# A change to a kernel

A Trainium2 kernel in raw Bass. Each change is traced through the code before it is run; then its result is given, and at the end why.

## The inputs

The reference program's inputs, by name, type and shape:

~~~text
x: float32 [625, 512]
src: int32 [10000]
dst: int32 [10000]
edge_attr_64: float32 [10000, 64]
edge_weight: float32 [10000]
node_vec1: float32 [625, 1]
L0_gnn_W_e: float32 [8, 512, 64]
L0_gnn_W_r: float32 [8, 512, 64]
L0_gnn_a: float32 [8, 320]
L0_ffn_w_gate: float32 [1408, 512]
L0_ffn_w_up: float32 [1408, 512]
L0_ffn_w_down: float32 [512, 1408]
L1_gnn_Wm: float32 [512, 256]
L1_gnn_bm: float32 [256]
L1_gnn_W1: float32 [512, 128]
L1_gnn_b1: float32 [128]
L1_gnn_gamma: float32 [128]
L1_gnn_beta: float32 [128]
L1_gnn_W2: float32 [128, 512]
L1_gnn_b2: float32 [512]
L1_ffn_gate_w: float32 [512, 8]
L1_ffn_W1: float32 [8, 512, 64]
L1_ffn_W2: float32 [8, 64, 512]
L1_ffn_W3: float32 [8, 512, 64]
L2_gnn_Ws: float32 [3, 576, 512]
L2_gnn_bs: float32 [3, 512]
L2_gnn_gammas: float32 [3, 512]
L2_gnn_betas: float32 [3, 512]
L2_ffn_Wg: float32 [512, 8]
L2_ffn_W1: float32 [8, 512, 64]
L2_ffn_b1: float32 [8, 64]
L2_ffn_W2: float32 [8, 64, 512]
L2_ffn_b2: float32 [8, 512]
L3_gnn_f_w1: float32 [64, 16]
L3_gnn_f_b1: float32 [16]
L3_gnn_f_w2: float32 [16, 16]
L3_gnn_f_b2: float32 [16]
L3_gnn_s1_w: float32 [4, 16, 512]
L3_gnn_s1_b: float32 [4, 512]
L3_gnn_b1_w: float32 [4, 16, 512]
L3_gnn_b1_b: float32 [4, 512]
L3_gnn_wq: float32 [4, 512, 512]
L3_gnn_bq: float32 [4, 512]
L3_gnn_wk: float32 [4, 512, 512]
L3_gnn_bk: float32 [4, 512]
L3_gnn_wv: float32 [4, 512, 512]
L3_gnn_bv: float32 [4, 512]
L3_gnn_wo: float32 [4, 512, 512]
L3_gnn_bo: float32 [4, 512]
L3_gnn_s2_w: float32 [4, 16, 512]
L3_gnn_s2_b: float32 [4, 512]
L3_gnn_b2_w: float32 [4, 16, 512]
L3_gnn_b2_b: float32 [4, 512]
L3_gnn_m_w1: float32 [4, 512, 512]
L3_gnn_m_b1: float32 [4, 512]
L3_gnn_m_w2: float32 [4, 512, 512]
L3_gnn_m_b2: float32 [4, 512]
L3_ffn_gate_w: float32 [8, 512]
L3_ffn_biases: float32 [8]
L3_ffn_w1: float32 [8, 512, 1024]
L3_ffn_w3: float32 [8, 512, 1024]
L3_ffn_w2: float32 [8, 1024, 512]
L3_ffn_sw1: float32 [512, 1024]
L3_ffn_sw3: float32 [512, 1024]
L3_ffn_sw2: float32 [1024, 512]
~~~

## The kernel

This version passes the check below. Parts that the changes do not touch are left out, as marked.

~~~python
from contextlib import ExitStack, contextmanager
import numpy as np
import concourse.bass as bass
from concourse import mybir
F32, F32R, BF16, I16, I32, U32 = (mybir.dt.float32, mybir.dt.float32r, mybir.dt.bfloat16,
                                  mybir.dt.int16, mybir.dt.int32, mybir.dt.uint32)
ALU, ACT, AX = mybir.AluOpType, mybir.ActivationFunctionType, mybir.AxisListType
N, E, D = 625, 10000, 512
P, NT = 125, 5
ET = E // P
K4 = D // 128
HEADS0, DH0 = 8, 64
# ... lines 13 to 16 left out
BANK = 512
MAIN, TAIL = BANK, N - BANK
MAGIC = 12582912.0
STEP = 16
# ... lines 21 to 27 stand in the diff
C_END = C_SEL + D
R_BM, R_B1, R_G1, R_BE1, R_B2, R_G2, R_BE2, R_FB1 = 0, 256, 384, 512, 640, 1152, 2688, 4224
R_END = 4736
class Tally:
    def __init__(self, engine):
        self.engine, self.count, self.turn, self.per, self.base = engine, {}, None, {}, {}
    def add(self, sem, n=1):
        self.count[sem.name] = self.count.get(sem.name, 0) + n
        return self.now(sem)
    def now(self, sem):
        c = self.count.get(sem.name, 0)
        if self.turn is None:
            return c
        return self.turn * self.per.get(sem.name, 0) + c
    @contextmanager
    def loop(self, turn, trips, loops, name):
        per = loops[name].get(self.engine, {})
        self.turn, self.per, before = turn, per, dict(self.count)
        yield
        grew = {k: c - before.get(k, 0) for k, c in self.count.items() if c != before.get(k, 0)}
        for k, c in grew.items():
            self.count[k] += (trips - 1) * c
# ... lines 50 to 55 stand in the diff
        "act": {"diff_ready": 4},
        "dve": {"vector_step": 20, "onehot_used": 16, "gathered_0": 32, "gathered_1": 32, "abs_ready":
# ... lines 58 to 74 left out
    "block": {
# ... lines 76 to 78 left out
        "act": {"filled_T0": 5, "filled_T1": 5, "filled_N0": 8, "filled_N1": 7, "negmax_ready": 20,
               "filled_W0": 33, "filled_W1": 33, "modw_in": 64, "mod2_in": 64, "sums_ready": 3},
        "dve": {"vector_step": 65, "rstd_ready": 10, "y_ready": 10, "filled_T0": 5, "filled_T1": 5,
               "filled_N0": 8, "filled_N1": 7, "exp_ready": 20, "filled_W0": 33, "filled_W1": 33,
               "attn_rows_free": 1, "mlp_rows_free": 1, "mod_rounded": 2, "br_in": 16, "bias_added":
# ... lines 84 to 96 stand in the diff
}
TWO_PI = (6.28125, 2029.0 / 2 ** 20, 2.0 * np.pi - 6.28125 - 2029.0 / 2 ** 20)
WIDTHS = (D, D, 1408 - 2 * D)
SMALLS = 8
# ... lines 101 to 106 stand in the diff
    def __init__(self, ap, filled, taken):
        self.ap, self.filled, self.taken = ap, filled, taken
class Slots:
    def __init__(self, slots, tally):
        self.slots, self.tally, self.turn = slots, tally, {"T": 0, "W": 0, "N": 0}
    def next(self, kind):
        s = self.slots[kind][self.turn[kind] % 2]
        self.turn[kind] += 1
        first = self.tally.turn is None and self.tally.count.get(s.filled.name, 0) == 0
        before = None if first else self.tally.now(s.filled)
        return s, self.tally.add(s.filled), before
    def skip(self, **kinds):
        for kind, n in kinds.items():
            for _ in range(n):
                self.next(kind)
    def align(self):
        self.turn = {"T": 0, "W": 0, "N": 0}
def program(nc, a, out, loops):
    ctx = ExitStack()
    def sb(name, shape, dt=F32):
        return ctx.enter_context(nc.sbuf_tensor(name, shape, dt))
    def passing(name, shape, dt=F32):
        with nc.sbuf_tensor(name, shape, dt) as t:
            return t
    def sem(name):
# ... lines 132 to 144 stand in the diff
        EA1 = passing("EA1", [128, N])
        CONDR = sb("CONDR", [128, N], F32R)
        EA2 = sb("EA2", [128, N])
        MODW = sb("MODW", [128, 4, D])
        BR = sb("BR", [128, 3, D])
        CS = sb("CS", [128, C_END])
# ... lines 151 to 154 left out
        ONES = sb("ONES", [128, 128])
# ... lines 156 to 160 left out
        SM = sb("SM", [P, 64])
        DEN = sb("DEN", [P, 2, 4, NT])
        LG = sb("LG", [P, NT, 8])
        M8 = sb("M8", [P, NT, 8])
        I8 = sb("I8", [P, NT, 8], U32)
# ... lines 166 to 174 stand in the diff
        HM = sb("HM", [P, 2, 4, HEADS0])
        UV = sb("UV", [128, K4, 16])
        WG = sb("WG", [128, 3, K4, 8])
# ... lines 178 to 180 left out
        EB = sb("EB", [P, ET], BF16)
        HT_, XL_, PT_, KT_, V_, PR_ = 0, 2500, 5060, 8185, 10745, 13305
# ... lines 183 to 192 stand in the diff
                n *= s
            words = n if dt in (F32, I32, U32) else (n + 1) // 2
            v = AR[0:parts, at:at + words]
# ... lines 196 to 222 left out
        ZB = view(PR_ + 2500, P, BANK, dt=BF16)
        KEYT = view(HT_ + 2048, ET, P)
        ER = [view(PR_ + 256 * b, P, 4, 64) for b in range(4)]
        ERR = [view(PR_ + 1024 + 256 * b, P, 4, 64) for b in range(2)]
# ... lines 227 to 234 stand in the diff
        TSC = [view(PT_ + 5000 * b, P, N * HEADS0) for b in range(2)]
# ... lines 236 to 253 left out
        ID = CS[:, C_ID:C_ID + 128]
# ... lines 255 to 257 left out
        PS = ctx.enter_context(nc.psum_tensor("PS", [128, 8 * BANK], F32))
        slots = {}
        for kind, at, size in (("T", 0, BANK), ("W", 2 * BANK, 2 * BANK), ("N", 6 * BANK, BANK)):
# ... lines 261 to 264 left out
        def tail_of(c):
            at = 7 * BANK + TAIL * c if c < 4 else 6 * BANK
# ... lines 267 to 270 left out
        loaded = [sem("weights_in_0"), sem("weights_in_1")]
        rows_in, edge_in = sem("rows_in"), [sem(f"edge_in_{b}") for b in range(4)]
        modw_in, br_in, mod2_in, br2_in, noise_in = map(sem, ("modw_in", "br_in", "mod2_in", "br2_in", "noise_in"))
        weights_used = sem("weights_used")
# ... lines 275 to 284 left out
        graph_filled, graph_taken = sem("graph_filled"), sem("graph_taken")
# ... lines 286 to 298 left out
        layer_ready = sem("layer_ready")
# ... lines 300 to 312 stand in the diff
            sp.dma_start(X[0:P, :, :], a["x"].rearrange("(t p) d -> p t d", p=P)).then_inc(x_in, 16)
            sp.dma_start(CS[:, :], a["consts"]).then_inc(consts_in, 16)
            batch = [0]
            def load(mats):
                k = batch[0]
                batch[0] += 1
                if k >= 2:
                    sp.wait_ge(weights_used, k - 1)
                for dst, src in mats:
                    sp.dma_start(dst, src).then_inc(loaded[k % 2], 16)
                    landed[k % 2] += 16
            def mat(s, j, name, at=None):
                src = a[name] if at is None else a[name][at]
# ... lines 326 to 328 left out
            sp.wait_ge(clear_row_ready, 1)
            for t in range(NT):
                dst = pair_scores[N * P * t:N * P * (t + 1), :].rearrange("(p q) h -> p (q h)", p=P)
                for half in range(2):
                    sp.dma_start(dst[:, 2500 * half:2500 * (half + 1)], ZROW).then_inc(cleared, 16)
            sp.wait_ge(cleared, 16 * 2 * NT)
# ... lines 335 to 341 left out
            for t in range(1, NT):
                if t == 1:
                    sp.wait_ge(graph_taken, 3)
                if t >= 2:
                    sp.wait_ge(exp_ready, 1 + HEADS0 * (t - 1))
                src = pair_scores[N * P * t:N * P * (t + 1), :].rearrange("(p q) h -> p (q h)", p=P)
                sp.dma_start(TSC[t % 2], src).then_inc(pairs_in[t % 2], 16)
            load([mat(1, 0, "gate", 2), mat(1, 1, "up", 2), mat(1, 2, "down", 2)])
            sp.dma_start(ROWS, bcast(a["rows"], 0, R_END, P)).then_inc(rows_in, 16)
# ... lines 351 to 363 left out
            def mlp_rows(i):
                for r in range(4):
                    sp.dma_start(MODW[32 * r:32 * r + 17, 2:4, :], a["modw"][bass.ds(i, 1), :, 2:4, :]
# ... lines 367 to 372 stand in the diff
                attn_rows(i)
                sp.wait_ge(weights_used, i * 2 + k0 - 1)
                for j in range(3):
                    sp.dma_start(WR[:, 1, j, :], a["qkv"][bass.ds(i * 3 + j, 1)].rearrange(
                        "a p n -> (a p) n")).then_inc(loaded[1], 16)
                sp.wait_ge(mlp_rows_free, i + 1)
                mlp_rows(i)
                sp.wait_ge(weights_used, i * 2 + k0)
                for j in range(3):
                    sp.dma_start(WR[:, 0, j, :], a["omm"][bass.ds(i * 3 + j, 1)].rearrange(
                        "a p n -> (a p) n")).then_inc(loaded[0], 16)
# ... lines 384 to 406 stand in the diff
            psum = Slots(slots, n)
            mm = nc.tensor.matmul
            def fill(kind):
                s, _, before = psum.next(kind)
                if before is not None:
                    pe.wait_ge(s.taken, before)
                return s
            def weights(s, mats):
                pe.wait_ge(loaded[s], n.add(loaded[s], 16 * mats))
            def weights_done():
                pe.drain().then_inc(weights_used, 1)
# ... lines 418 to 423 left out
            def narrow(s, cols, pairs):
                for k, (lhs, rhs) in enumerate(pairs):
                    last = mm(s.ap[0:P, 0:cols], lhs, rhs, start=(k == 0), stop=(k == len(pairs) - 1))
                last.then_inc(s.filled, 1)
            def tile(t):
                return slice(P * t, P * (t + 1))
            def transpose_y():
                for t in range(NT):
                    s = fill("T")
                    pe.wait_ge(y_ready, n.add(y_ready))
                    for c in range(K4):
                        last = nc.tensor.transpose(s.ap[:, P * c:P * (c + 1)],
                                                   Y[0:P, t, 128 * c:128 * (c + 1)], ID[0:P, 0:P])
                    last.then_inc(s.filled, 1)
                all_taken("T")
            def all_taken(kinds):
                for kind in kinds:
                    for s in slots[kind]:
                        pe.wait_ge(s.taken, n.now(s.filled))
# ... lines 443 to 446 left out
            def logits(xs, w):
                s = fill("N")
                for t in range(NT):
                    terms = [(x, k) for x in xs for k in range(K4)]
                    for j, (x, k) in enumerate(terms):
                        last = mm(s.ap[0:P, 8 * t:8 * t + 8], x[:, k, tile(t)], w[:, k, :],
                                  start=(j == 0), stop=(j == len(terms) - 1))
                last.then_inc(s.filled, 1)
# ... lines 455 to 557 left out
            def transposed(k):
                s = fill("W")
                pe.wait_ge(weights_summed, n.add(weights_summed))
                for c in range(NT):
                    last = nc.tensor.transpose(s.ap[0:P, 128 * c:128 * c + P], SP0[k % 4][:, tile(c)],
                                               ID[0:P, 0:P])
                last.then_inc(s.filled, 1)
                return s, n.now(s.filled)
# ... lines 566 to 706 left out
            with pe.Fori(0, BLOCKS) as i, n.loop(i, BLOCKS, loops, "block"):
# ... lines 708 to 725 left out
                for h in range(HEADS3):
# ... lines 727 to 731 left out
                    moved = []
# ... lines 733 to 740 left out
                    def weights_of(k):
                        pe.wait_ge(moved[k][0].taken, moved[k][1])
# ... lines 743 to 746 left out
                pe.wait_ge(mod_split, n.add(mod_split))
# ... lines 748 to 755 left out
                all_taken("W")
                for t in range(NT):
                    s = fill("N")
                    narrow(s, D, [(HT[:, k, tile(t)], wm(0, 2)[:, k, :]) for k in range(K4)])
# ... lines 760 to 800 stand in the diff
            psum = Slots(slots, n)
            fn = nc.scalar.activation
            def take(kind):
                s, k, _ = psum.next(kind)
                act.wait_ge(s.filled, k)
                return s
            def tile(t):
                return slice(P * t, P * (t + 1))
            act.dma_start(ISRC[:, :], a["src_p"].bitcast(U32)).then_inc(index_in, 16)
            act.dma_start(IDST[:, :], a["dst_p"].bitcast(U32)).then_inc(index_in, 16)
            act.dma_start(FS[:, 7, :], a["edge_weight"]).then_inc(index_in, 16)
            act.dma_start(MODW[:, :, :], bcast(a["arow"], 0, 4 * D, 128).rearrange(
                "p (a b) -> p a b", a=4)).then_inc(arow_in, 16)
            act.dma_start(BR[:, 0, :], bcast(a["arow"], 4 * D, D, 128)).then_inc(arow_in, 16)
# ... lines 815 to 822 left out
            def transpose_y():
                for t in range(NT):
                    s = take("T")
                    fn(XT[:, :, tile(t)], s.ap[:, 0:4 * P].rearrange("p (c n) -> p c n", c=K4), ACT.Copy)\
                        .then_inc(s.taken, 1)
# ... lines 828 to 863 left out
            with act.Fori(0, TURNS) as i, n.loop(i, TURNS, loops, "weight"):
                done = 0
# ... lines 866 to 894 left out
            done = [0]
# ... lines 896 to 963 left out
            for u in range(3):
                n.add(loaded[(u + 1) % 2], 48)
                ahead = quantized(u + 1) if u < 2 else iter(())
# ... lines 967 to 1026 left out
            with act.Fori(0, BLOCKS) as i, n.loop(i, BLOCKS, loops, "block"):
# ... lines 1028 to 1045 left out
                for h in range(HEADS3):
# ... lines 1047 to 1060 left out
                    fn(XT[:, h, :], s.ap[:, 0:N], ACT.Copy).then_inc(s.taken, 1)
                psum.skip(N=NT, W=NT)
                transpose_y()
                for m in range(K4):
                    s = take("W")
                    fn(HT[:, m, :], s.ap[:, 0:N], ACT.Relu,
# ... lines 1067 to 1108 stand in the diff
            g = nc.gpsimd
            g.memset(ONES[:, :], 1.0).then_inc(start_done, 1)
            g.memset(TWOS[:, :], 2.0).then_inc(start_done, 1)
            g.memset(HALF[:, :], -0.5).then_inc(start_done, 1)
            g.memset(COMB[:, :, :], 1.0).then_inc(start_done, 1)
            g.memset(EA2[:, :], 0.0).then_inc(start_done, 1)
            g.iota(IOTA[:, :], pattern=[[1, N]], base=0, channel_multiplier=0).then_inc(start_done, 1)
# ... lines 1116 to 1128 left out
            def gather(m, b):
                g.tensor_copy(IDS[:, 2 * b:2 * b + 1], ISRC[:, bass.ds(m, 1)]).then_inc(pool_step, 1)
# ... lines 1131 to 1133 left out
                for k, dst in enumerate((HS[b], HD[b])):
                    g.indirect_dma_start(
                        out=dst, out_offset=None, in_=hr_rows,
                        in_offset=bass.IndirectOffsetOnAxis(ap=IDS[:, 2 * b + k:2 * b + k + 1], axis=0))\
# ... lines 1138 to 1169 left out
            ahead = signed(0)
            for k in range(NT * HEADS0):
# ... lines 1172 to 1174 left out
                if k % 3 == 2 and k >= 5:
                    next(ahead, None)
            for _ in ahead:
                pass
            inverse_roots([NT - 1])
# ... lines 1180 to 1185 stand in the diff
            inverse_roots()
            for l in range(3):
# ... lines 1188 to 1198 left out
            with pool.Fori(0, BLOCKS) as i, n.loop(i, BLOCKS, loops, "block"):
                add_bias(br_in, 1)
                inverse_roots()
# ... lines 1202 to 1207 stand in the diff
            psum = Slots(slots, n)
            v = nc.vector
            def take(kind):
                s, k, _ = psum.next(kind)
                dve.wait_ge(s.filled, k)
                return s
            def step(ins):
                ins.then_inc(vector_step, 1)
                dve.wait_ge(vector_step, n.add(vector_step))
# ... lines 1217 to 1222 left out
            def tile(t):
                return slice(P * t, P * (t + 1))
# ... lines 1225 to 1241 left out
            def add_to_stream(t, s, scalar=None, dst=X):
                if scalar is None:
                    v.tensor_tensor(dst[0:P, t, :], s.ap[0:P, :], dst[0:P, t, :], ALU.add)\
                     .then_inc(s.taken, 1)
                else:
                    v.scalar_tensor_tensor(dst[0:P, t, :], s.ap[0:P, :], scalar, dst[0:P, t, :],
                                           ALU.mult, ALU.add).then_inc(s.taken, 1)
                dve.wait_ge(s.taken, n.now(s.filled))
# ... lines 1250 to 1481 left out
            def shares(first):
                step(v.tensor_copy(TW[:, :, 3:5], I8[:, :, 0:2]))
                numbers = CS[0:P, C_I8:C_I8 + 8].unsqueeze(1).broadcast_to([P, NT, 8])
                for r, z in enumerate((M8, LG)):
                    step(v.tensor_tensor(z[:, :, :], numbers, TW[:, :, 3 + r:4 + r].broadcast_to([P, NT, 8]),
                                         ALU.is_equal))
                    share = TW[:, :, first + r:first + r + 1].broadcast_to([P, NT, 8])
                    step(v.tensor_tensor(z[:, :, :], z[:, :, :], share, ALU.mult))
                return v.tensor_tensor(COMB[:, :, 0:8], M8[:, :, :], LG[:, :, :], ALU.add)
            def logits():
                s = take("N")
                v.tensor_copy(LG[:, :, :], s.ap[0:P, 0:8 * NT].rearrange("p (t e) -> p t e", t=NT))\
                 .then_inc(s.taken, 1)
                dve.wait_ge(s.taken, n.now(s.filled))
# ... lines 1496 to 1601 left out
            with dve.Fori(0, BLOCKS) as i, n.loop(i, BLOCKS, loops, "block"):
# ... lines 1603 to 1625 left out
                for h in range(HEADS3):
# ... lines 1627 to 1639 left out
                    else:
                        step(v.reciprocal(DEN[:, h % 2, 3, :], DEN[:, h % 2, 3, :]))
                        for t in range(NT):
                            v.tensor_scalar(probs[:, t, :], probs[:, t, :], DEN[:, h % 2, 3, t:t + 1],
                                            None, ALU.mult).then_inc(last_prob_ready, 1)
# ... lines 1645 to 1663 left out
            dve.wait_ge(rstd_ready, n.add(rstd_ready, NT))
            def joined(t):
# ... lines 1666 to 1685 stand in the diff
                step(v.max(M8[:, t, :], LG[:, t, :]))
            step(v.tensor_copy(TW[:, :, 0:2], M8[:, :, 0:2]))
            v.tensor_copy(SM[:, 4:5], SM[:, 3:4]).then_inc(negmax_ready, 1)
            step(v.tensor_tensor(LG[:, :, :], LG[:, :, :], BI[:, :].unsqueeze(1).broadcast_to([P, NT, 8]),
# ... lines 1690 to 1695 stand in the diff
            step(v.tensor_tensor(TW[:, :, 2], TW[:, :, 0], TW[:, :, 1], ALU.add))
# ... lines 1697 to 1725 stand in the diff
def padded(w, rows, cols):
    out = np.zeros((rows, cols), w.dtype)
# ... lines 1728 to 1802 left out
~~~

## The check

Each version is built for the chip and then run in the instruction-level simulator with its race detector on. The run must end, and the outputs must be finite and agree with the reference within bounds. A version can fail by a data race, a semaphore race, a deadlock, NaN or inf, wrong values, a read of memory that it has not written, or a refusal by the build. The simulator fills memory that was never written with NaN and refuses most reads of bytes that still belong to an earlier tile.

## Change 1, to the kernel above

~~~diff
--- before.py
+++ after.py
@@ -21,7 +21,14 @@
 TURNS = ET // STEP
 GATHERS_A, GATHERS_B = 4, 12
 AHEAD = 4
-UNITS = 18
+EXPERTS = 8
+ROWS_A_SLOT = 128
+SPARE = 9
+SLOTS_X = EXPERTS + SPARE
+SHARED_0, ROUTED_0 = 0, NT
+SHARED_1 = NT + 2 * SLOTS_X
+LAST_UNIT = SHARED_1 + NT
+RING = 14
 HOTS = 4
 ROWLEN = D + 2 * HEADS0
 C_ID, C_TRI, C_I8, C_FREQ, C_SHIFT, C_FRAC, C_DUMP, C_SEL = 0, 128, 253, 261, 262, 263, 264, 265
@@ -50,6 +57,7 @@
         wrong = grew != {k: v for k, v in per.items() if v}
         self.turn, self.per = None, {}
         assert not wrong, (name, self.engine, grew)
+SLOT_LOADS = (0, 2, 6, 11, SLOTS_X)
 LOOPS = {
     "count": {
         "pe": {"onehot_ready": 16},
@@ -84,13 +92,6 @@
                10},
         "pool": {"var_ready": 10, "y_ready": 10, "br_in": 16, "br2_in": 16},
     },
-    "expert": {
-        "pe": {"filled_T0": 5, "filled_T1": 5, "filled_N0": 15, "filled_N1": 15, "split_ready": 6},
-        "act": {"filled_T0": 5, "filled_T1": 5, "filled_N0": 15, "filled_N1": 15, "weights_in_0": 48,
-               "weights_in_1": 48},
-        "dve": {"filled_T0": 5, "filled_T1": 5, "filled_N0": 15, "filled_N1": 15, "hi_ready": 10,
-               "rounded": 6},
-    },
     "abs": {
         "act": {"diff_ready": 2},
     },
@@ -101,6 +102,33 @@
 def groups_of(u):
     return ([(j, c, WIDTHS[u]) for j in range(2) for c in range(K4)]
             + [(2, c, D) for c in range(WIDTHS[u] // 128)])
+def unit_of(s, u):
+    return ROUTED_0 + 2 * s + u
+def is_shared(k):
+    return k < ROUTED_0 or k >= SHARED_1
+def matrix_of(k, j):
+    if k < ROUTED_0:
+        return j
+    if k >= SHARED_1:
+        return 3 + 6 * SLOTS_X + j
+    return 3 + 3 * (k - ROUTED_0) + j
+def last_unit_of(m):
+    if m < 3:
+        return ROUTED_0 - 1
+    return min(ROUTED_0 + (m - 3) // 3, LAST_UNIT - 1)
+def rows_of(k):
+    return P if is_shared(k) else ROWS_A_SLOT
+def slot_moved_after(k):
+    s, odd = divmod(k - (ROUTED_0 - 1), 2)
+    return s if not odd and 0 <= s < SLOTS_X else None
+def moved_before(k):
+    return sum(ROUTED_0 - 1 + 2 * s < k for s in range(SLOTS_X))
+def sum_of(k):
+    if k < ROUTED_0:
+        return k
+    if k >= SHARED_1:
+        return NT + SLOTS_X + k - SHARED_1
+    return NT + (k - ROUTED_0) // 2
 def bcast(row, at, n, parts):
     return row[bass.ds(at, n)].partition_broadcast(parts)
 class Slot:
@@ -132,13 +160,14 @@
         return ctx.enter_context(nc.semaphore(name))
     hr_rows = nc.dram_tensor("hr_rows", [N, ROWLEN], F32, kind="Internal").ap()
     pair_scores = nc.dram_tensor("pair_scores", [N * N + 128, HEADS0], F32, kind="Internal").ap()
+    x_slots = nc.dram_tensor("x_slots", [ROWS_A_SLOT * SLOTS_X, D], F32, kind="Internal").ap()
+    y_slots = nc.dram_tensor("y_slots", [ROWS_A_SLOT * SLOTS_X, D], F32, kind="Internal").ap()
     with ctx:
         X = sb("X", [128, NT, D])
-        Y = passing("Y", [128, NT, D])
-        HTL = sb("HTL", [128, NT * D], F32R)[:, 0:K4 * N].rearrange("p (c n) -> p c n", c=K4)
-        XT = passing("XT", [128, K4, N])
-        XTH = sb("XTH", [128, K4, N], F32R)
+        Y = sb("Y", [128, NT, D])
+        XT = sb("XT", [128, K4, N])
         WR = sb("WR", [128, 2, 3, K4 * D])
+        XG = passing("XG", [128, SLOTS_X, D])
         CNT = sb("CNT", [P, NT, N])
         MASK = sb("MASK", [P, NT, N], BF16)
         G = sb("G", [P, NT, N])
@@ -166,9 +195,11 @@
         TW = sb("TW", [P, NT, 6])
         COMB = sb("COMB", [P, NT, 9])
         ISRC = sb("ISRC", [P, ET], U32)
-        IDST = sb("IDST", [P, ET], U32)
+        IDST_ROWS = sb("IDST", [128, ET], U32)
+        IDST = IDST_ROWS[0:P, :]
         SIDX = sb("SIDX", [P, ET], U32)
-        FS = sb("FS", [P, 9, ET])
+        FS_ROWS = sb("FS", [128, 9 * ET])
+        FS = FS_ROWS[0:P, :].rearrange("p (r e) -> p r e", r=9)
         IDS = sb("IDS", [P, 3 * AHEAD], U32)
         TS = sb("TS", [P, AHEAD, HEADS0])
         SUMS = sb("SUMS", [P, 2, HEADS0])
@@ -183,10 +214,7 @@
         AR = passing("AR", [128, PR_ + R_END])
         with nc.sbuf_tensor("AR_blocks", [128, PR_ + NT * N], F32):
             MODR = passing("MODR", [128, 2, D], F32R)
-        WHI = sb("WHI", [128, 3, K4, D], F32R)
-        WLO = sb("WLO", [128, 3, K4, D], F32R)
-        XTL = sb("XTL", [128, K4, N], F32R)
-        HTH = sb("HTH", [128, K4, N], F32R)
+        ctx.enter_context(nc.sbuf_tensor("AR_rest", [128, PR_ + R_END], F32))
         def view(at, parts, *shape, dt=F32):
             n = 1
             for s in shape:
@@ -227,8 +255,24 @@
         S1 = [view(PR_ + 3524 + 256 * b, P, 4, 128, dt=BF16) for b in range(2)]
         S2 = [view(PR_ + 4036 + 132 * b, P, 4, 66, dt=BF16) for b in range(2)]
         GF = G[:, :, :].rearrange("p a b -> p (a b)")
-        HID = CNT[:, :, :].rearrange("p a b -> p (a b)")[:, 0:NT * D].rearrange(
-            "p (t c) -> p t c", t=NT)
+        RING_W = [WR[:, 1 - h, j, :] for h in range(2) for j in range(3)] + [
+            AR[:, K4 * D * r:K4 * D * (r + 1)] for r in range(RING - 6)]
+        HID = [AR[:, K4 * D * (RING - 6) + D * b:K4 * D * (RING - 6) + D * (b + 1)] for b in range(2)]
+        XGT = [MODW[:, b, :].rearrange("p (c n) -> p c n", c=K4) for b in range(2)]
+        HTX = [MODW[:, 2 + b, :].rearrange("p (c n) -> p c n", c=K4) for b in range(2)]
+        YO = [BR[:, b, :] for b in range(2)]
+        GB = [XG[0:P, j, :] for j in range(2 * NT)]
+        ABOVE = FS_ROWS[0:P, 0:P]
+        BELOW8 = FS_ROWS[:, 128:192].rearrange("p (a b) -> p a b", a=EXPERTS)
+        SLOT_NO, PART = FS_ROWS[:, 192:192 + SPARE], FS_ROWS[:, 204:205]
+        OVER, OVER_AT, OVER_END, JUMP, HOME = (FS_ROWS[:, 208 + 8 * i:216 + 8 * i] for i in range(5))
+        GRID = FS_ROWS[:, 256:256 + 8 * SPARE].rearrange("p (s e) -> p s e", e=EXPERTS)
+        PLACE, PLACE0, PLACE1 = (FS_ROWS[0:P, 336 + 40 * i:376 + 40 * i].rearrange(
+            "p (t e) -> p t e", t=NT) for i in range(3))
+        SEAT = FS_ROWS[0:P, 456:456 + 2 * NT]
+        OWNER = FS_ROWS[:, 468:468 + SPARE]
+        PIDX = ISRC[:, 0:2 * NT]
+        WIDX = IDST_ROWS[:, 0:2 * SPARE].rearrange("p (u s) -> p u s", u=2)
         KROW = GF[:, 0:20 * P].rearrange("p (m e) -> p m e", e=P)
         HRN = CNT[:, :, :].rearrange("p a b -> p (a b)")[:, 0:NT * ROWLEN].rearrange(
             "p (t c) -> p t c", t=NT)
@@ -300,13 +344,27 @@
         attn_rows_free, mlp_rows_free = sem("attn_rows_free"), sem("mlp_rows_free")
         cond_rounded, cond_split = sem("cond_rounded"), sem("cond_split")
         mod_rounded, mod_split = sem("mod_rounded"), sem("mod_split")
-        hi_ready, rounded, split_ready = sem("hi_ready"), sem("rounded"), sem("split_ready")
+        ring_in = [sem(f"expert_weights_in_{r}") for r in range(RING)]
+        gate_filled, gate_taken = sem("gate_filled"), sem("gate_taken")
+        up_filled, hidden_ready = sem("up_filled"), sem("hidden_ready")
+        turned, turned_taken, unit_done = sem("turned"), sem("turned_taken"), sem("unit_done")
+        sum_added, sum_copied = sem("sum_added"), sem("sum_copied")
+        slots_zeroed, slots_written = sem("slots_zeroed"), sem("slots_written")
+        slots_in = [sem(f"slots_in_{b}") for b in range(4)]
+        slots_out = [sem(f"slots_out_{b}") for b in range(2)]
+        tables_ready, picks_ready, ranks_ready = sem("tables_ready"), sem("picks_ready"), sem("ranks_ready")
+        ranks_taken = sem("ranks_taken")
+        seats_ready, owners_ready = sem("seats_ready"), sem("owners_ready")
+        arena_free, routed_in = sem("arena_free"), sem("routed_in")
         normed_before = []
         landed = [0, 0]
         emb_ready, sin_ready = sem("emb_ready"), sem("sin_ready")
         out_ready, out_done = sem("out_ready"), sem("out_done")
-        def store_x(eng):
-            eng.drain().then_inc(out_ready, 1)
+        def room_for(eng, m):
+            of = m - RING
+            done = last_unit_of(of) + 1
+            j = of % 3
+            eng.wait_ge((gate_filled, up_filled, unit_done)[j], done)
         block = ctx.enter_context(nc.Block())
         def loads(sp):
             n = Tally("sp")
@@ -367,6 +425,12 @@
                                  .rearrange("a p b n -> (a p) b n")).then_inc(mod2_in, 16)
                 sp.dma_start(BR[0:P, 2, :], bcast(a["brow"], i * 3 * D + 2 * D, D, P)).then_inc(br2_in, 16)
             sp.dma_start(EMN, bcast(a["noise"], 0, N, 64)).then_inc(noise_in, 16)
+            sp.wait_ge(mod_split, 1)
+            for q in range(4):
+                sp.dma_start(x_slots[512 * q:512 * (q + 1), :].rearrange("(p s) d -> p s d", p=128),
+                             MODW[:, :, :]).then_inc(slots_zeroed, 16)
+            sp.dma_start(x_slots[2048:2048 + 128, :], MODW[:, 0, :]).then_inc(slots_zeroed, 16)
+            sp.wait_ge(slots_zeroed, 16 * 5)
             k0 = batch[0]
             with sp.Fori(0, BLOCKS) as i:
                 sp.wait_ge(attn_rows_free, i + 1)
@@ -384,23 +448,50 @@
             for s in range(2):
                 landed[s] += 48 * BLOCKS
             k1 = k0 + 2 * BLOCKS
-            def unit_weights(i, u):
+            def matrix(m):
+                if m == 0:
+                    sp.wait_ge(weights_used, k1 - 1)
+                elif m == 3:
+                    sp.wait_ge(weights_used, k1)
+                elif m == 6:
+                    sp.wait_ge(arena_free, 1)
+                elif m >= RING:
+                    room_for(sp, m)
+                return ring_in[m % RING]
+            def shared_weights(u):
                 for j, x in enumerate(("x_a", "x_b", "x_c")):
-                    src = a[x][bass.ds(i * 2 + u, 1)].rearrange("a p n -> (a p) n")
-                    sp.dma_start(WR[:, 1 - u, j, :], src).then_inc(loaded[1 - u], 16)
-            for u in range(2):
-                sp.wait_ge(weights_used, k1 + u - 1)
-                unit_weights(0, u)
-            with sp.Fori(1, UNITS // 2) as i:
+                    m = matrix_of((SHARED_0, SHARED_1)[u], j)
+                    landed_in = matrix(m)
+                    sp.dma_start(RING_W[m % RING], a[x][2 * EXPERTS + u]).then_inc(landed_in, 16)
+            def expert_weights(e, u):
+                for j, x in enumerate(("x_a", "x_b", "x_c")):
+                    m = matrix_of(unit_of(e, u), j)
+                    landed_in = matrix(m)
+                    sp.dma_start(RING_W[m % RING], a[x][2 * e + u]).then_inc(landed_in, 16)
+            def slot_rows(b):
+                lo, hi = SLOT_LOADS[b], SLOT_LOADS[b + 1]
+                sp.dma_start(XG[:, lo:hi, :], x_slots[ROWS_A_SLOT * lo:ROWS_A_SLOT * hi, :].rearrange(
+                    "(s p) d -> p s d", p=ROWS_A_SLOT)).then_inc(slots_in[b], 16)
+            shared_weights(0)
+            expert_weights(0, 0)
+            expert_weights(0, 1)
+            expert_weights(1, 0)
+            sp.wait_ge(slots_written, 16 * 2 * NT)
+            sp.wait_ge(owners_ready, 1)
+            for b in range(4):
+                slot_rows(b)
+            expert_weights(1, 1)
+            for e in range(2, EXPERTS):
                 for u in range(2):
-                    sp.wait_ge(split_ready, i * 6 + 3 * u - 3)
-                    unit_weights(i, u)
+                    expert_weights(e, u)
+            shared_weights(1)
         @block.sync
         def _(sp):
             loads(sp)
-            sp.wait_ge(out_ready, 1)
-            sp.dma_start(out.rearrange("(t p) d -> p t d", p=P), X[0:P, :, :]).then_inc(out_done, 16)
-            sp.wait_ge(out_done, 16)
+            for t in range(NT):
+                sp.wait_ge(out_ready, t + 1)
+                sp.dma_start(out[P * t:P * (t + 1), :], X[0:P, t, :]).then_inc(out_done, 16)
+            sp.wait_ge(out_done, 16 * NT)
         @block.tensor
         def _(pe):
             n = Tally("pe")
@@ -760,41 +851,97 @@
                 weights_done()
                 psum.align()
             transpose_y()
-            logits([XTH[:, :, :].bitcast(F32), XTL[:, :, :].bitcast(F32)], WG[:, 2])
+            logits([XT], WG[:, 2])
             psum.align()
-            def product(t, high, low, j):
-                s = fill("N")
-                narrow(s, D, [(x[:, k, tile(t)], w[:, j, k, :]) for k in range(K4)
-                              for x, w in ((high, WHI), (low, WHI), (high, WLO))])
-                return s, n.now(s.filled)
-            def unit():
-                pe.wait_ge(split_ready, n.add(split_ready))
+            def bank(b, rows, cols=D):
+                return PS[0:rows, BANK * b:BANK * b + cols]
+            def moving(k, j):
+                m = matrix_of(k, j)
+                if not is_shared(k) or k in (SHARED_0, SHARED_1):
+                    pe.wait_ge(ring_in[m % RING], 16 * (m // RING + 1))
+                return RING_W[m % RING].rearrange("p (c n) -> p c n", c=K4)
+            def stationary(k, c):
+                if is_shared(k):
+                    return XT[:, c, tile((k - SHARED_0) if k < ROUTED_0 else (k - SHARED_1))]
+                return XGT[(k - ROUTED_0) // 2 % 2][:, c, :]
+            def gate(k):
+                w = moving(k, 0)
+                if k >= 2:
+                    pe.wait_ge(gate_taken, k - 1)
+                if not is_shared(k) and (k - ROUTED_0) % 2 == 0:
+                    pe.wait_ge(turned_taken, k + moved_before(k))
+                for c in range(K4):
+                    last = mm(bank(2 + k % 2, rows_of(k)), stationary(k, c), w[:, c, :],
+                              start=(c == 0), stop=(c == K4 - 1))
+                last.then_inc(gate_filled, 1)
+            def up(k):
+                w = moving(k, 1)
+                if k >= 2:
+                    pe.wait_ge(hidden_ready, k - 1)
+                for c in range(K4):
+                    last = mm(bank(4 + k % 2, rows_of(k)), stationary(k, c), w[:, c, :],
+                              start=(c == 0), stop=(c == K4 - 1))
+                last.then_inc(up_filled, 1)
+            def turn(n, src, rows):
+                if n >= 2:
+                    pe.wait_ge(turned_taken, n - 1)
+                for c in range(K4):
+                    last = nc.tensor.transpose(PS[:, BANK * (n % 2) + rows * c:BANK * (n % 2) + rows * (c + 1)],
+                                               src[0:rows, 128 * c:128 * (c + 1)], ID[0:rows, 0:rows])
+                last.then_inc(turned, 1)
+            def down(k):
+                w = moving(k, 2)
+                pe.wait_ge(turned_taken, k + 1 + moved_before(k + 1))
+                u = 0 if is_shared(k) else (k - ROUTED_0) % 2
+                n, rows = sum_of(k), rows_of(k)
+                if u == 0 and n == 1:
+                    pe.wait_ge(ranks_taken, 1)
+                if u == 0 and n >= 2:
+                    before = n - 2
+                    if before < NT:
+                        pe.wait_ge(sum_added, before + 1)
+                    elif before < NT + SLOTS_X:
+                        pe.wait_ge(sum_copied, before - NT + 1)
+                    else:
+                        pe.wait_ge(sum_added, before - SLOTS_X + 1)
+                for c in range(K4):
+                    last = mm(bank(6 + n % 2, rows), HTX[k % 2][:, c, 0:rows], w[:, c, :],
+                              start=(u == 0 and c == 0),
+                              stop=((is_shared(k) or u == 1) and c == K4 - 1))
+                last.then_inc(unit_done, 1)
+            def ranks():
+                pe.wait_ge(tables_ready, 1)
+                pe.wait_ge(picks_ready, 1)
+                picks = COMB[:, :, 0:8]
+                at = 7 * BANK
+                mm(PS[0:P, at:at + 8 * NT], ABOVE, picks, start=True, stop=False, skip_group_check=True)
+                for t in range(NT - 1):
+                    mm(PS[0:P, at + 8 * (t + 1):at + 8 * NT], ONES[0:P, 0:P],
+                       picks[:, t:t + 1, :].broadcast_to([P, NT - 1 - t, 8]),
+                       start=False, stop=(t == NT - 2), skip_group_check=True)
                 for t in range(NT):
-                    product(t, XTH, XTL, 0)
-                pe.wait_ge(split_ready, n.add(split_ready))
-                hidden = [product(t, XTH, XTL, 1) for t in range(NT)]
-                moved = []
-                def transposed(t):
-                    s = fill("T")
-                    pe.wait_ge(hidden[t][0].taken, hidden[t][1])
-                    for c in range(K4):
-                        last = nc.tensor.transpose(s.ap[:, P * c:P * (c + 1)],
-                                                   HID[:, t, 128 * c:128 * (c + 1)], ID[0:P, 0:P])
-                    last.then_inc(s.filled, 1)
-                    moved.append((s, n.now(s.filled)))
-                for t in range(NT - 1):
-                    transposed(t)
-                pe.wait_ge(split_ready, n.add(split_ready))
-                for t in range(NT):
-                    pe.wait_ge(moved[t][0].taken, moved[t][1])
-                    product(t, HTH, HTL, 2)
-                    if t == 0:
-                        transposed(NT - 1)
-            with pe.Fori(0, UNITS // 2 - 1) as i, n.loop(i, UNITS // 2 - 1, loops, "expert"):
-                for u in range(2):
-                    unit()
-            for u in range(2):
-                unit()
+                    last = mm(PS[0:128, at + 64:at + 72], ONES[0:P, 0:128], picks[:, t, :],
+                              start=(t == 0), stop=(t == NT - 1), skip_group_check=True)
+                last.then_inc(ranks_ready, 1)
+            for k in range(LAST_UNIT + 1):
+                if k < LAST_UNIT:
+                    gate(k)
+                if k:
+                    pe.wait_ge(hidden_ready, k)
+                    turn(k - 1 + moved_before(k), HID[(k - 1) % 2], rows_of(k - 1))
+                s = slot_moved_after(k)
+                if s is not None:
+                    for b in range(4):
+                        if s == SLOT_LOADS[b]:
+                            pe.wait_ge(slots_in[b], 16)
+                    turn(k + moved_before(k), XG[:, s, :], ROWS_A_SLOT)
+                if k < LAST_UNIT:
+                    up(k)
+                if k == 0:
+                    all_taken("N")
+                    ranks()
+                if k:
+                    down(k - 1)
         @block.scalar
         def _(act):
             n = Tally("act")
@@ -1067,42 +1214,41 @@
                        bias=PC[:, bass.ds(i * 12 + 8 + m, 1)]).then_inc(s.taken, 1)
                 psum.skip(N=NT)
                 psum.align()
-            def rounded_transpose(dst):
-                for t in range(NT):
-                    s = take("T")
-                    fn(dst[:, :, tile(t)], s.ap[:, 0:4 * P].rearrange("p (c n) -> p c n", c=K4), ACT.Copy)\
-                        .then_inc(hi_ready, 1)
-            def round_matrix(s, j):
-                if j == 0:
-                    act.wait_ge(loaded[s], n.add(loaded[s], 48))
-                fn(WHI[:, j].rearrange("p c n -> p (c n)"), WR[:, s, j, :], ACT.Copy).then_inc(rounded, 1)
-            for s in range(2):
-                n.count[loaded[s].name] = landed[s]
-            rounded_transpose(XTH)
+            transpose_y()
             psum.skip(N=1)
-            round_matrix(1, 0)
-            round_matrix(1, 1)
             router_exp(TW[:, :, 0:2], scale=-1.0)
             psum.align()
-            def unit(s, ahead=True):
-                for slot in slots["N"]:
-                    act.wait_ge(slot.filled, n.now(slot.filled))
-                round_matrix(s, 2)
-                for t in range(NT):
-                    slot = take("N")
-                    fn(HID[:, t, :], slot.ap[0:P, :], ACT.Silu).then_inc(slot.taken, 1)
-                if ahead:
-                    round_matrix(1 - s, 0)
-                psum.skip(N=NT)
-                rounded_transpose(HTH)
-                if ahead:
-                    round_matrix(1 - s, 1)
-                psum.skip(N=NT)
-            with act.Fori(0, UNITS // 2 - 1) as i, n.loop(i, UNITS // 2 - 1, loops, "expert"):
-                for u in range(2):
-                    unit(1 - u)
-            unit(1)
-            unit(0, ahead=False)
+            def bank(b, rows, cols=D):
+                return PS[0:rows, BANK * b:BANK * b + cols]
+            def turned_copy(n, dst, rows):
+                act.wait_ge(turned, n + 1)
+                fn(dst[:, :, 0:rows], bank(n % 2, 128, K4 * rows).rearrange("p (c n) -> p c n", c=K4),
+                   ACT.Copy).then_inc(turned_taken, 1)
+            def slot_store(s):
+                act.wait_ge(sum_copied, s + 1)
+                act.dma_start(y_slots[ROWS_A_SLOT * s:ROWS_A_SLOT * (s + 1), :], YO[s % 2])\
+                   .then_inc(slots_out[s % 2], 16)
+            for k in range(LAST_UNIT + 1):
+                if k < LAST_UNIT:
+                    act.wait_ge(gate_filled, k + 1)
+                    fn(HID[k % 2][0:rows_of(k), :], bank(2 + k % 2, rows_of(k)), ACT.Silu).then_inc(gate_taken, 1)
+                if k >= 2 and not is_shared(k - 2) and (k - 2 - ROUTED_0) % 2 == 1:
+                    slot_store((k - 2 - ROUTED_0) // 2)
+                if k:
+                    if k >= 3:
+                        act.wait_ge(unit_done, k - 2)
+                    turned_copy(k - 1 + moved_before(k), HTX[(k - 1) % 2], rows_of(k - 1))
+                s = slot_moved_after(k)
+                if s is not None:
+                    if s >= 2:
+                        act.wait_ge(up_filled, unit_of(s - 2, 1) + 1)
+                    turned_copy(k + moved_before(k), XGT[s % 2], ROWS_A_SLOT)
+                if k and not is_shared(k - 1) and (k - 1 - ROUTED_0) % 2 == 1:
+                    s = (k - 1 - ROUTED_0) // 2
+                    act.wait_ge(unit_done, k)
+                    if s >= 2:
+                        act.wait_ge(slots_out[s % 2], 16 * (s // 2))
+                    fn(YO[s % 2], bank(6 + sum_of(k - 1) % 2, ROWS_A_SLOT), ACT.Copy).then_inc(sum_copied, 1)
         @block.gpsimd
         def _(pool):
             n = Tally("pool")
@@ -1180,6 +1326,15 @@
             for u in (1, 2):
                 for _ in signed(u):
                     pass
+            pool.wait_ge(graph_taken, 3)
+            g.iota(ABOVE, pattern=[[1, P]], base=0, channel_multiplier=-1,
+                   allow_small_or_imprecise_dtypes=True).then_inc(tables_ready, 1)
+            g.iota(BELOW8, pattern=[[1, EXPERTS], [-1, EXPERTS]], base=0, channel_multiplier=0,
+                   allow_small_or_imprecise_dtypes=True).then_inc(tables_ready, 1)
+            g.iota(SLOT_NO, pattern=[[1, SPARE]], base=0, channel_multiplier=0,
+                   allow_small_or_imprecise_dtypes=True).then_inc(tables_ready, 1)
+            g.iota(PART, pattern=[[1, 1]], base=0, channel_multiplier=1,
+                   allow_small_or_imprecise_dtypes=True).then_inc(tables_ready, 1)
             inverse_roots()
             inverse_roots()
             inverse_roots()
@@ -1202,6 +1357,33 @@
                 add_bias(br2_in, 2)
                 inverse_roots()
             inverse_roots()
+            pool.wait_ge(slots_zeroed, 16 * 5)
+            pool.wait_ge(seats_ready, 1)
+            for t in range(NT):
+                for r in range(2):
+                    g.indirect_dma_start(
+                        out=x_slots, out_offset=bass.IndirectOffsetOnAxis(
+                            ap=PIDX[:, NT * r + t:NT * r + t + 1], axis=0),
+                        in_=Y[0:P, t, :], in_offset=None).then_inc(slots_written, 16)
+            pool.wait_ge(owners_ready, 1)
+            for s in range(SPARE):
+                for u in range(2):
+                    for j, x in enumerate(("x_a", "x_b", "x_c")):
+                        m = matrix_of(unit_of(EXPERTS + s, u), j)
+                        room_for(pool, m)
+                        g.indirect_dma_start(
+                            out=RING_W[m % RING], out_offset=None,
+                            in_=a[x].rearrange("a p n -> (a p) n"),
+                            in_offset=bass.IndirectOffsetOnAxis(ap=WIDX[:, u, s:s + 1], axis=0))\
+                         .then_inc(ring_in[m % RING], 16)
+            for b in range(2):
+                pool.wait_ge(slots_out[b], 16 * ((SLOTS_X + 1 - b) // 2))
+            for t in range(NT):
+                for r in range(2):
+                    g.indirect_dma_start(
+                        out=GB[2 * t + r], out_offset=None, in_=y_slots,
+                        in_offset=bass.IndirectOffsetOnAxis(
+                            ap=PIDX[:, NT * r + t:NT * r + t + 1], axis=0)).then_inc(routed_in, 16)
         @block.vector
         def _(dve):
             n = Tally("dve")
@@ -1666,20 +1848,13 @@
                 step(v.tensor_tensor(X[0:P, t, :], X[0:P, t, :], XL[:, t, :], ALU.add))
                 stats(t, X[0:P, t, :])
             followed(joined, norm_y)
-            def rest_of_transpose(dst, high):
-                for t in range(NT):
-                    s = take("T")
-                    dve.wait_ge(hi_ready, n.add(hi_ready))
-                    v.tensor_tensor(dst[:, :, tile(t)], s.ap[:, 0:4 * P].rearrange("p (c n) -> p c n", c=K4),
-                                    high[:, :, tile(t)].bitcast(F32), ALU.subtract).then_inc(s.taken, 1)
-            def split_matrix(s, j):
-                dve.wait_ge(rounded, n.add(rounded))
-                v.tensor_tensor(WLO[:, j].rearrange("p c n -> p (c n)"), WR[:, s, j, :],
-                                WHI[:, j].rearrange("p c n -> p (c n)").bitcast(F32), ALU.subtract)\
-                 .then_inc(split_ready, 1)
-            rest_of_transpose(XTL, XTH)
-            split_matrix(1, 0)
-            split_matrix(1, 1)
+            v.tensor_copy(SM[:, 4:5], SM[:, 3:4]).then_inc(arena_free, 1)
+            dve.wait_ge(tables_ready, 4)
+            step(v.tensor_scalar(ABOVE, ABOVE, 0.0, None, ALU.is_gt))
+            step(v.tensor_scalar(BELOW8, BELOW8, 0.0, None, ALU.is_gt))
+            v.tensor_scalar(HOME, CS[:, C_I8:C_I8 + 8], float(ROWS_A_SLOT), None, ALU.mult).then_inc(tables_ready, 1)
+            dve.wait_ge(tables_ready, 5)
+            psum.skip(T=NT)
             logits()
             dve.wait_ge(small_in, 16 * SMALLS)
             for t in range(NT):
@@ -1690,6 +1865,12 @@
                                  ALU.add))
             for t in range(NT):
                 best_two(LG[:, t, :], t)
+            step(v.tensor_copy(TW[:, :, 3:5], I8[:, :, 0:2]))
+            numbers = CS[0:P, C_I8:C_I8 + 8].unsqueeze(1).broadcast_to([P, NT, 8])
+            for r, z in enumerate((M8, LG)):
+                step(v.tensor_tensor(z[:, :, :], numbers, TW[:, :, 3 + r:4 + r].broadcast_to([P, NT, 8]),
+                                     ALU.is_equal))
+            v.tensor_tensor(COMB[:, :, 0:8], M8[:, :, :], LG[:, :, :], ALU.add).then_inc(picks_ready, 1)
             dve.wait_ge(exp_ready, n.add(exp_ready))
             step(v.tensor_scalar(TW[:, :, 0:2], TW[:, :, 0:2], 1.0, None, ALU.add))
             step(v.reciprocal(TW[:, :, 0:2], TW[:, :, 0:2]))
@@ -1697,29 +1878,73 @@
             step(v.reciprocal(TW[:, :, 2], TW[:, :, 2]))
             step(v.tensor_tensor(TW[:, :, 0:2], TW[:, :, 0:2], TW[:, :, 2:3].broadcast_to([P, NT, 2]),
                                  ALU.mult))
-            step(shares(0))
             psum.align()
-            def unit(s, share, ahead=True):
-                split_matrix(s, 2)
-                gates = [psum.next("N") for t in range(NT)]
-                for t in range(NT):
-                    slot = take("N")
-                    dve.wait_ge(gates[t][0].taken, gates[t][1])
-                    v.tensor_tensor(HID[:, t, :], HID[:, t, :], slot.ap[0:P, :], ALU.mult)\
-                     .then_inc(slot.taken, 1)
-                    if t == 0 and ahead:
-                        split_matrix(1 - s, 0)
-                rest_of_transpose(HTL, HTH)
-                for t in range(NT):
-                    add_to_stream(t, take("N"), COMB[:, t, share])
-                    if t == 1 and ahead:
-                        split_matrix(1 - s, 1)
-            with dve.Fori(0, UNITS // 2 - 1) as i, n.loop(i, UNITS // 2 - 1, loops, "expert"):
-                for u in range(2):
-                    unit(1 - u, bass.ds(i, 1))
-            unit(1, slice(8, 9))
-            unit(0, slice(8, 9), ahead=False)
-            store_x(dve)
+            def bank(b, rows, cols=D):
+                return PS[0:rows, BANK * b:BANK * b + cols]
+            def seats():
+                dve.wait_ge(ranks_ready, 1)
+                rank = PS[0:P, 7 * BANK:7 * BANK + 8 * NT].rearrange("p (t e) -> p t e", t=NT)
+                total = PS[0:128, 7 * BANK + 64:7 * BANK + 72]
+                step(v.tensor_scalar(OVER, total, float(ROWS_A_SLOT), None, ALU.is_gt))
+                for q in range(2, -(-N // ROWS_A_SLOT)):
+                    step(v.scalar_tensor_tensor(OVER, total, float(ROWS_A_SLOT * q), OVER, ALU.is_gt, ALU.add))
+                step(v.tensor_tensor(GRID[:, 0:EXPERTS, :], BELOW8,
+                                     OVER.unsqueeze(1).broadcast_to([128, EXPERTS, EXPERTS]), ALU.mult))
+                step(v.tensor_reduce(OVER_AT, GRID[:, 0:EXPERTS, :], AX.X, ALU.add))
+                step(v.tensor_tensor(OVER_END, OVER_AT, OVER, ALU.add))
+                step(v.tensor_scalar(JUMP, OVER_AT, float(ROWS_A_SLOT), float(ROWS_A_SLOT * (EXPERTS - 1)),
+                                     ALU.mult, ALU.add))
+                step(v.tensor_tensor(JUMP, JUMP, HOME, ALU.subtract))
+                over = lambda z: z[0:P, :].unsqueeze(1).broadcast_to([P, NT, EXPERTS])
+                step(v.scalar_tensor_tensor(PLACE, rank, float(ROWS_A_SLOT), over(JUMP), ALU.is_ge, ALU.mult))
+                step(v.tensor_tensor(PLACE, PLACE, over(HOME), ALU.add))
+                v.tensor_tensor(PLACE, PLACE, rank, ALU.add).then_inc(ranks_taken, 1)
+                dve.wait_ge(ranks_taken, 1)
+                step(v.tensor_tensor(PLACE0, PLACE, M8[:, :, :], ALU.mult))
+                step(v.tensor_tensor(PLACE1, PLACE, LG[:, :, :], ALU.mult))
+                step(v.tensor_reduce(SEAT[:, 0:NT], PLACE0, AX.X, ALU.add))
+                step(v.tensor_reduce(SEAT[:, NT:2 * NT], PLACE1, AX.X, ALU.add))
+                v.tensor_copy(PIDX, SEAT).then_inc(seats_ready, 1)
+                step(v.tensor_tensor(GRID, SLOT_NO.unsqueeze(2).broadcast_to([128, SPARE, EXPERTS]),
+                                     OVER_END.unsqueeze(1).broadcast_to([128, SPARE, EXPERTS]), ALU.is_ge))
+                step(v.tensor_reduce(OWNER, GRID, AX.X, ALU.add))
+                step(v.tensor_scalar(OWNER, OWNER, float(EXPERTS - 1), 256.0, ALU.min, ALU.mult))
+                step(v.tensor_scalar(OWNER, OWNER, PART, None, ALU.add))
+                step(v.tensor_copy(WIDX[:, 0, :], OWNER))
+                v.tensor_scalar(WIDX[:, 1, :], OWNER, 128.0, None, ALU.add).then_inc(owners_ready, 1)
+            def add_routed(t):
+                for r in range(2):
+                    last = v.scalar_tensor_tensor(X[0:P, t, :], GB[2 * t + r], TW[:, t, r:r + 1], X[0:P, t, :],
+                                                  ALU.mult, ALU.add)
+                    if r == 0:
+                        step(last)
+                return last
+            def add_shared(k):
+                t = k if k < ROUTED_0 else k - SHARED_1
+                dve.wait_ge(unit_done, k + 1)
+                last = v.tensor_tensor(X[0:P, t, :], bank(6 + sum_of(k) % 2, P), X[0:P, t, :], ALU.add)
+                last.then_inc(sum_added, 1)
+                dve.wait_ge(sum_added, t + 1 + (0 if k < ROUTED_0 else NT))
+            for k in range(LAST_UNIT + 1):
+                if k < LAST_UNIT:
+                    rows, b = rows_of(k), k % 2
+                    dve.wait_ge(up_filled, k + 1)
+                    dve.wait_ge(gate_taken, k + 1)
+                    v.tensor_tensor(HID[b][0:rows, :], HID[b][0:rows, :], bank(4 + b, rows), ALU.mult)\
+                     .then_inc(hidden_ready, 1)
+                if k == 0:
+                    seats()
+                if k == LAST_UNIT:
+                    step(add_routed(NT - 1))
+                if k and is_shared(k - 1):
+                    add_shared(k - 1)
+                if k == LAST_UNIT - 2:
+                    dve.wait_ge(routed_in, 16 * 2 * NT)
+                if k in (LAST_UNIT - 2, LAST_UNIT - 1):
+                    for t in (2 * (k - LAST_UNIT + 2), 2 * (k - LAST_UNIT + 2) + 1):
+                        add_routed(t).then_inc(out_ready, 1)
+                if k == LAST_UNIT:
+                    v.tensor_copy(SM[:, 4:5], SM[:, 3:4]).then_inc(out_ready, 1)
     return nc
 def mat(w):
     return np.ascontiguousarray(w.reshape(K4, 128, -1).transpose(1, 0, 2)).reshape(128, -1)
~~~

### Trace

1. The diff, hunk by hunk.
- Constants: EXPERTS=8, SPARE=9, SLOTS_X=17, ROUTED_0=5, SHARED_1=5+34=39, LAST_UNIT=44, RING=14. UNITS goes.
- `SLOT_LOADS` is added and the "expert" loop table goes.
- Helpers for units, matrices, slots and sums are added.
- DRAM `x_slots` and `y_slots` are added. Y and XT become `sb`; XG is a passing tensor of [128,17,512] laid before CNT.
- IDST and FS get 128 rows. WHI, WLO, XTL and HTH go; `AR_rest` keeps the arena.
- Views: RING_W over WR and AR, HID in AR, XGT and HTX in MODW, YO in BR, GB in XG, tables in FS.
- Semaphores: `ring_in`, `gate_filled`, `gate_taken`, `up_filled`, `hidden_ready`, `turned`, `turned_taken`, `unit_done` and the slot semaphores.
- SP: writes x_slots from MODW, loads the ring, stores per tile.
- PE: gate in banks 2/3, up in 4/5, turns in 0/1, sums in 6/7, ranks in 7.
- ACT: Silu, copies of turns, slot sums and stores.
- Pool: tables, scatter, spare weights, gather.
- DVE: seats, products, additions to X.

2. XG space. Is XG inside what follows it? XG takes 17*512 = 8704 words a partition. CNT 3125, MASK 1563, G 3125, CONDR 625 and EA2 625 make 9063 words, so in the printed order XG ends inside EA2, short of MODW. SP fills XG only after `slots_written` reaches 160 and `owners_ready` reaches 1, both downstream of the router. The block work on the aliased names is over by then.

3. Ring space. RING_W holds 6 pieces in WR and 8 in AR, the latter ending at word 8*2048 = 16384. HID adds 1024, giving 17408. AR has 13305+4736 = 18041 words, so it fits.

4. Ring counts. Can a load overwrite a matrix in use? m=14 gives `of`=0, `last_unit_of(0)`=4, j=0, so `gate_filled` >= 5: units 0 to 4 all use matrix 0. m=51 (pool) gives `of`=37, unit 5+34//3=16, j=1, so `up_filled` >= 17. m=105 (SP) gives `of`=91, unit 34, j=1, so `up_filled` >= 35. In each case j equals `of % 3`. PE waits 16*(m//14+1), and each slot gets its next 16 only after the former matrix was consumed. `eng.wait_ge((gate_filled, up_filled, unit_done)[j], done)` closes this.

5. x_slots. Five DMAs cover 4*512+128 = 2176 = 128*17 rows, every row. SP then waits `slots_zeroed` >= 80 before `attn_rows(0)`. The DMAs stand behind `sp.wait_ge(mod_split, 1)`. The increments of `mod_split`, and what MODW then holds, are in lines left out; nothing is concluded from them.

6. PSUM at the handover. Does gate(0) hit a bank still being read? Banks 2 to 5 were kind W, and each block runs `all_taken("W")` before its last products. Banks 0 and 1 were kind T, drained by `all_taken("T")` at the end of `transpose_y`. The router used bank 6; `all_taken("N")` precedes `ranks()` in bank 7 and down(0) in bank 6. down(1) in bank 7 waits `ranks_taken` >= 1, which DVE raises after its reads of rank and total. This closes.

7. Turn numbers, by hand. `moved_before(k)` counts the s with 4+2s < k: it is 0 for k up to 4, 1 for k=5 and 6, 2 for k=7 and 8. `slot_moved_after(k)` is None for k=0 (divmod(-4,2) gives s=-2), for k=2 (s=-1) and for odd k; it is 0 at k=4.
- k=0: no turn.
- k=1: turn(0). k=2: turn(1). k=3: turn(2).
- k=4: turn(3) for unit 3, then turn(4) for slot 0.
- k=5: turn(5) for unit 4, placed after gate(5).
- k=6: turn(6), then turn(7) for slot 1.
The numbers have no gap, and the bank alternates by n%2. `turn` waits `turned_taken` >= n-1, which covers turn n-2 in the same bank.

8. The waits on `turned_taken`. Does each name a count that turns already issued can supply? The semaphore is new, and its only printed increment is `ACT.Copy).then_inc(turned_taken, 1)` in `turned_copy`, once per turn.
- down(k) waits `k + 1 + moved_before(k + 1)`. down(4), issued at k=5, needs 5+1 = 6. Unit 4 is turn(5), the sixth. Correct, and already issued by then.
- gate(k) for the first unit of a slot waits `pe.wait_ge(turned_taken, k + moved_before(k))`. gate(5) needs 5+1 = 6. The data it needs is slot 0 in XGT[0], which is turn(4), the fifth. Turns issued before gate(5) are 0 to 4, five in all.
So gate(5) asks for a sixth copy.

9. Could the sixth copy come from elsewhere? It is turn(5). In the PE loop, `gate(k)` stands first and `turn(k - 1 + moved_before(k), ...)` after it, so turn(5) sits behind the blocked wait on the same queue. On ACT, iteration 5 starts with `act.wait_ge(gate_filled, k + 1)`, that is 6. The gate_filled increments come only from gate: units 0 to 4 supply 5, and the sixth is gate(5). ACT would in any case also need `turned` >= 6, which turn(5) raises. No other engine raises either semaphore.

10. Is the count in step 7 off by one? The unit turns start at k=1, so before gate(5) the iterations 1 to 4 give 4 of them, k-1 in general. Adding one slot turn gives k-1+moved_before(k) = 5. The wait is one higher. At k=7 the supply is 6+2 = 8 and the wait is 9; at k=37 it is 36+17 = 53 against 54. Every even-offset routed gate has the same excess, and k=5 is the first met.

11. The rest, briefly.
- HID reuse: PE's `hidden_ready` >= k precedes turn(k-1). ACT's Silu for k has `gate_filled` >= k+1, and PE issued turn(k-2) before gate(k), so the read is ahead of the overwrite; the Trainium skill's PSUM page gives program order for matmuls.
- HTX reuse: ACT waits `unit_done` >= k-2 before copying unit k-1, so down(k-3) is done.
- YO reuse: slot s waits 16*(s//2) on its parity's semaphore, which counts the stores of the earlier slots of that parity.
- Seat arithmetic stays in small exact integers in fp32.
- The final gathers wait for all 9 and 8 stores: 16*9 for parity 0 and 16*8 for parity 1.

12. Weighing. The cycle is inside the printed lines: PE at gate(5) waits for `turned_taken` 6, ACT waits for `gate_filled` 6 before it can copy turn(5), and turn(5) stands behind gate(5). DVE then waits on `up_filled` 6, pool on ring space and SP on output tiles, so nothing frees it. It depends on no data and no timing. The left-out lines around `mod_split` are a lesser uncertainty. The forecast is a deadlock at the first routed unit.

Verdict before the run: it deadlocks (chance of passing: 3 in 100).

### Result

The version deadlocked.

~~~text
DeadlockException: Deadlock detected!
simulate(): machine quiescent with 22 timeline(s) still parked — deadlock:
  Core 0: PE waits for ACT, ACT waits for PE.
  The program has branches, so an instruction said to be still to come may never run.
  Core 0: PE is stuck at I-3934 (Matmult, kernel.py:874): turned_taken (Sem204) is 5 and must be >= 6. ACT I-6439 (Activation, kernel.py:1225) would add 1, but comes 2 instructions after I-6436, where ACT is stuck; 55 more instructions would add to it.
  Core 0: ACT is stuck at I-6436 (Activation, kernel.py:1234): gate_filled (Sem199) is 5 and must be >= 6. PE I-3937 (Matmult, kernel.py:874) would add 1, but comes 3 instructions after I-3934, where PE is stuck; 38 more instructions would add to it.
  Core 0: PL is stuck at I-7402 (RegisterMove, just before kernel.py:1374): up_filled (Sem201) is 5 and must be >= 17. PE I-3949 (Matmult, kernel.py:882) would add 1, but comes 13 instructions after I-3934, where PE is stuck; 38 more instructions would add to it.
  Core 0: DVE is stuck at I-11
~~~

## Trying a fix

Steps 8 to 10 found this: PE at `gate(5)` needs `turned_taken` 6 and has 5, while ACT needs `gate_filled` 6 to copy the turn behind that gate. The wait must name turns already issued, k - 1 + moved_before(k); the wait in `down` is correct.

~~~diff
--- before.py
+++ after.py
@@ -870,5 +870,5 @@
                     pe.wait_ge(gate_taken, k - 1)
                 if not is_shared(k) and (k - ROUTED_0) % 2 == 0:
-                    pe.wait_ge(turned_taken, k + moved_before(k))
+                    pe.wait_ge(turned_taken, k - 1 + moved_before(k))
                 for c in range(K4):
                     last = mm(bank(2 + k % 2, rows_of(k)), stationary(k, c), w[:, c, :],
~~~

gate(5) now waits for 5, raised by the copy of slot 0 into XGT[0]; gate(37) waits for 53, the last slot's copy. The data stays guarded and the cycle is gone. The ring reloads, spare experts, slot stores and final gathers run for the first time, so a fault hidden there could show. Their printed counts close by hand: 16 * 9 and 16 * 8 stores, and five `out_ready` increments. Chance of passing: 86 in 100.

The patched version stopped with an error in the simulator.

~~~text
RuntimeError: Attempt to update semaphore #194 expert_weights_in_9 in software dma but it must start at 0 and instead its value is 48
~~~

### A second try, on top of the first

The first cause was right: gate(5) passes, and a fault that the deadlock hid shows. The message says that a software DMA first updates `expert_weights_in_9` at 48, where 0 is required. SP loads matrices 9, 23 and 37 into piece 9, raising it by 3 * 16 = 48. Pool's first spare matrix is 3 + 6 * 8 = 51, and 51 % 14 = 9, so its indirect DMA adds to the same semaphore. The change set this off with `.then_inc(ring_in[m % RING], 16)` in the pool program; all 14 pieces have the slip. The Trainium skill's DMA page asks for a dedicated semaphore that is 0 at first DMA use. A repair needs separate semaphores for pool's matrices 51 to 104, and counts for PE split by issuer, those of 105 to 107 included.

~~~diff
--- before.py
+++ after.py
@@ -346,4 +346,13 @@
         mod_rounded, mod_split = sem("mod_rounded"), sem("mod_split")
         ring_in = [sem(f"expert_weights_in_{r}") for r in range(RING)]
+        spare_in = [sem(f"spare_weights_in_{r}") for r in range(RING)]
+        def landing(m):
+            first, end = 3 + 6 * EXPERTS, 3 + 6 * SLOTS_X
+            spares = (m - first) // RING
+            if m < first:
+                return ring_in[m % RING], 16 * (m // RING + 1)
+            if m < end:
+                return spare_in[m % RING], 16 * (spares + 1)
+            return ring_in[m % RING], 16 * (m // RING + 1 - spares)
         gate_filled, gate_taken = sem("gate_filled"), sem("gate_taken")
         up_filled, hidden_ready = sem("up_filled"), sem("hidden_ready")
@@ -859,5 +868,5 @@
                 m = matrix_of(k, j)
                 if not is_shared(k) or k in (SHARED_0, SHARED_1):
-                    pe.wait_ge(ring_in[m % RING], 16 * (m // RING + 1))
+                    pe.wait_ge(*landing(m))
                 return RING_W[m % RING].rearrange("p (c n) -> p c n", c=K4)
             def stationary(k, c):
@@ -1376,5 +1385,5 @@
                             in_=a[x].rearrange("a p n -> (a p) n"),
                             in_offset=bass.IndirectOffsetOnAxis(ap=WIDX[:, u, s:s + 1], axis=0))\
-                         .then_inc(ring_in[m % RING], 16)
+                         .then_inc(spare_in[m % RING], 16)
             for b in range(2):
                 pool.wait_ge(slots_out[b], 16 * ((SLOTS_X + 1 - b) // 2))
~~~

Pool's semaphores start at 0. PE waits for 16 at matrix 51 and 64 at 93; matrix 105 is the fifth SP load of piece 7, so 80, and 107 the fourth of piece 9, so 64. `room_for` still orders each reload after the last use. The new risk is 14 more semaphores: counting on from 204, the printed ones reach about 241, below 256. The spare experts and the final gathers are still untried. Chance of passing: 84 in 100.

The patched version passed the check.

The pass confirms the two waits together. The patch cures both faults: `gate` asks for the copy that it reads, and each weight semaphore has one issuer. It adds no wait and gives up only 14 semaphores; it was not run on a chip. The first try was wrong to say that the ring reloads run for the first time in it: `gate_filled` and `up_filled` at 5 already let matrices 14 and 15 reload.

## Why change 1 failed

Two rules decide the case. The first comes from the code: a wait must not ask for an increment that depends on instructions behind it on its own queue. A chip would hang too, since each engine takes its own stream in order and no other increment exists; that was not run. Before the change, `pe.wait_ge(moved[t][0].taken, moved[t][1])` used a count recorded when the turn was issued, so it could not run ahead of it.

The second comes from the Trainium skill's page "DMA: Bandwidth & Descriptors": a DMA gets a dedicated semaphore, which must be 0 at its first DMA use. The simulator enforced this for the software DMA. What an SP load has already raised breaks it, however exact the counts of PE are and however well `room_for` orders the reloads. Before the change, the printed expert weights were all loaded by SP, on `loaded`, and Pool issued none of them.

The trace in hindsight. The forecast was right. Steps 8 and 9 decided it, finding both unmet waits, and step 10 recounted the excess correctly (8 against 9, 53 against 54). Step 12 is false in "SP on output tiles": SP is still loading. At m=16, `room_for` has `of`=2 and waits `unit_done` >= 5, while down(4) stands behind `gate(5)` and only 4 exist. Step 4 checked the order and the totals of `ring_in`, which hold, but not that SP and Pool both raise it, and called the matter closed; the run after the first try refused exactly that. Step 5 left open what MODW holds at `mod_split`, because those lines are left out; the patched version keeps that part and passed, so under the same check the doubt falls.

To carry over. When a software pipeline waits on one cumulative count fed by two interleaved kinds of work, count for the first unit of each kind what has been issued before the wait, and check that the wait asks for no more than that. When a second engine takes over part of a stream of DMAs, check also who else raises its semaphore, and from what value it starts.
